# A change to a kernel

A Trainium2 kernel in Tile. Each change is traced through the code before it is run; then its result is given, and at the end why.

## The kernel

This version passes the check below. Parts that the changes do not touch are left out, as marked.

~~~python
import math
from collections import namedtuple
from contextlib import ExitStack
import concourse.bass as bass
import concourse.tile as tile
from concourse import bass_isa, mybir
from concourse.bass import ds
from concourse.masks import make_identity
F32 = mybir.dt.float32
I32 = mybir.dt.int32
BF16 = mybir.dt.bfloat16
AF = mybir.ActivationFunctionType
ALU = mybir.AluOpType
AX = mybir.AxisListType
PSUM = bass.MemoryType.PSUM
DRAM = bass.MemoryType.DRAM
P = 125
D = 256
# ... lines 19 to 22 left out
        self.tc, self.nc, self.N, self.E = tc, tc.nc, n, e
        self.NT = n // P
        assert self.NT * P == n
        self.groups = [(g, min(4, self.NT - g)) for g in range(0, self.NT, 4)]
        self.T = -(-e // 1024) * 8
        nc = self.nc
        self.ident = cpool.tile([128, 128], F32, name="ident")
        make_identity(nc, self.ident)
        self.ones_row = cpool.tile([1, 128], F32, name="ones_row")
        nc.vector.memset(self.ones_row, 1.0)
        self.ones_col = cpool.tile([128, 1], F32, name="ones_col")
# ... lines 34 to 36 left out
        self.bd = cpool.tile([128, 128], F32, name="bd")
# ... lines 38 to 40 left out
def pools(k, stack, sbuf=(), psum=()):
    out = []
    for name, bufs in sbuf:
        out.append(stack.enter_context(k.tc.tile_pool(name=name, bufs=bufs)))
    for name, bufs in psum:
        out.append(stack.enter_context(k.tc.tile_pool(name=name, bufs=bufs, space=PSUM)))
    return out
def load_w(k, pool, w, name):
    kk, m = w.shape
    t = pool.tile([128, kk // 128, m], F32, name=name, tag=name)
    k.nc.sync.dma_start(t, w.rearrange("(c p) m -> p c m", p=128))
    return t
def load_col(k, pool, b, name):
    m = b.shape[0]
    t = pool.tile([128, m // 128], F32, name=name, tag=name)
    k.nc.sync.dma_start(t, b.rearrange("(c p) -> p c", p=128))
    return t
def load_row(k, pool, b, name):
    m = b.shape[0]
    t = pool.tile([1, m], F32, name=name, tag=name)
    k.nc.sync.dma_start(t, b.rearrange("(a m) -> a m", a=1))
    return t
# ... lines 63 to 66 left out
    st = pool.tile([P, k.NT, 6], F32, name="ln_st", tag="ln_st")
# ... lines 68 to 79 left out
def ln_to_T(k, pool, pp, src, dstT, g=None, b=None, keep=None):
    nc = k.nc
    mv, rs = ln_stats(k, pool, src)
    for g0, ng in k.groups:
# ... lines 84 to 106 left out
        nc.tensor.matmul(ps, lhs(c), w(c), start=(c == 0), stop=(bias is None and c == n_chunks - 1))
# ... lines 108 to 111 left out
    nj = w1.shape[2] // 128
    for g0, ng in k.groups:
# ... lines 114 to 134 left out
        row = pp.tile([128, 512], F32, name="row", tag="row")
# ... lines 136 to 147 left out
    nc, N, T, E = k.nc, k.N, k.T, k.E
# ... lines 149 to 152 left out
    mult = keep.tile([128, T], F32, name="mult")
    spot = keep.tile([128, T], I32, name="spot")
    with ExitStack() as st:
        p1, wp, pp = pools(k, st, [("edge", 1), ("edge_w", 3)], [("edge_ps", 4)])
# ... lines 157 to 222 left out
    for ix, row in zip(index, rows):
# ... lines 224 to 230 left out
def after(k, ins, others):
    for other in others:
        k.tc.add_manual_dep(
            ins.ins, other.ins.name,
            mybir.DependencyInfo(mybir.DependencyClass.Sync, mybir.DependencyReason.DATA),
            reason="rows of the table",
        )
def l0_mix(k, x, a, y_out):
    nc, N, NT = k.nc, k.N, k.NT
    scale = 32.0 ** -0.25
    with ExitStack() as st:
        big, wts, wp, hp, pp, cx = pools(
            k, st, [("m_big", 1), ("m_w", 2), ("m_work", 2), ("m_hid", 2)], [("m_ps", 2), ("m_cx", 1)]
        )
        y = big.tile([P, NT, D], F32, name="y")
        for g0, ng in k.groups:
            nc.sync.dma_start(y[:, g0 : g0 + ng], tok(x)[:, g0 : g0 + ng])
        hT = big.tile([128, 2, N], F32, name="hT")
        kT = big.tile([128, 2, N], F32, name="kT")
# ... lines 250 to 349 left out
        for g0, ng in k.groups:
            nc.sync.dma_start(tok(y_out)[:, g0 : g0 + ng], y[:, g0 : g0 + ng])
def l0_conv(k, hT, counts, a, n):
    nc, N, NT = k.nc, k.N, k.NT
    with ExitStack() as st:
        big, wts = pools(k, st, [("c_big", 1), ("c_w", 1)])
        qT = big.tile([128, 2, N], F32, name="qT")
        kT = big.tile([128, 2, N], F32, name="kT")
# ... lines 358 to 425 left out
                        mx = wp.tile([P, 8], F32, name="mx", tag="mx")
# ... lines 427 to 459 left out
                        dg = wp.tile([P, P], F32, name="dg", tag="dg")
# ... lines 461 to 486 left out
    nc, NT = k.nc, k.NT
# ... lines 488 to 530 left out
SLOTS = [
    64, 44, 42, 40, 40, 38, 38, 36, 36, 36, 34, 34, 34, 32, 32, 32, 32, 30, 30, 30, 28, 28, 26, 26, 22
]
SUB = 8
Order = namedtuple("Order", "perm near base some slots bias fill")
def gather(k, out, table, index):
    return k.nc.gpsimd.indirect_dma_start(
        out=out, out_offset=None, in_=table,
        in_offset=bass.IndirectOffsetOnAxis(ap=index, axis=0),
    )
def node_order(k, dram, src, dst, keep, tmp, pp, over):
    nc, N, NT, T, E = k.nc, k.N, k.NT, k.T, k.E
    total = sum(SLOTS)
    NQ, NB = len(SLOTS), max(SLOTS)
# ... lines 545 to 547 left out
    base = keep.tile([128, NQ], I32, name="base")
    some = keep.tile([128, NQ], F32, name="some")
    slots = keep.tile([128, total], I32, name="slots")
    bias = keep.tile([128, total], F32, name="bias")
    lo = keep.tile([128, NQ], F32, name="lo")
    hi = keep.tile([128, NQ], F32, name="hi")
    at = keep.tile([128, NB], F32, name="at")
# ... lines 555 to 557 left out
    one, wp = tmp
    sd = one.tile([128, T + 1], I32, name="sd")
    nc.vector.memset(sd, N)
    rows = dst[0 : full * T].rearrange("(p t) -> p t", t=T)
# ... lines 562 to 565 left out
    last = dst[full * T : E].rearrange("(p t) -> p t", p=1)
# ... lines 567 to 571 left out
    ps = pp.tile([128, 512], F32, name="cps", tag="cps")
    nc.tensor.transpose(ps[:, :128], sf[:, 0:1].to_broadcast([128, 128]), k.ident)
    heads = one.tile([128, 128], F32, name="heads")
# ... lines 575 to 579 left out
    row = one.tile([P, NT], F32, name="row")
# ... lines 581 to 589 left out
    first = one.tile([P, NT], F32, name="first")
# ... lines 591 to 600 left out
    nc.vector.scalar_tensor_tensor(first, row, float(T), first, op0=ALU.mult, op1=ALU.add)
# ... lines 602 to 608 left out
    ps = pp.tile([128, 512], F32, name="cps", tag="cps")
# ... lines 610 to 615 left out
    nc.gpsimd.iota(
        at, pattern=[[1, NB]], base=0, channel_multiplier=0, allow_small_or_imprecise_dtypes=True
# ... lines 618 to 621 left out
        cls.unsqueeze(2).to_broadcast([P, NT, NB]), op=ALU.is_equal,
# ... lines 623 to 629 left out
    before = one.tile([P, NT + 1, NB], F32, name="before")
# ... lines 631 to 636 left out
        ps = pp.tile([128, 512], F32, name="cps", tag="cps")
# ... lines 638 to 643 left out
        ps = pp.tile([128, 512], F32, name="cps", tag="cps")
# ... lines 645 to 649 left out
    sums = [one.tile([P, NB], F32, name=f"sums{b}") for b in range(2)]
# ... lines 651 to 660 left out
        pos, pos, sums[b].unsqueeze(1).to_broadcast([P, NT, NB]), op=ALU.add
# ... lines 662 to 687 left out
    pl = one.tile([128, NQ, 4], F32, name="pl")
# ... lines 689 to 697 left out
    more = one.tile([128, NQ], F32, name="more")
    nc.vector.tensor_tensor(more, pl[:, :, 2], caps, op=ALU.is_gt)
    nc.vector.tensor_reduce(over[:, 1:2], more, axis=AX.X, op=ALU.max)
    nc.vector.tensor_scalar(some, pl[:, :, 2], 0.5, None, op0=ALU.is_gt)
    src1 = src.rearrange("(e one) -> e one", one=1)
    def fill(i):
        o, s = sum(SLOTS[:i]), SLOTS[i]
        gather(k, slots[:, o : o + s], src1, base[:, i : i + 1])
        b = bias[:, o : o + s]
        nc.vector.tensor_scalar(b, at[:, :s], lo[:, i : i + 1], None, op0=ALU.is_ge)
        nc.vector.scalar_tensor_tensor(
            b, at[:, :s], hi[:, i : i + 1], b, op0=ALU.is_lt, op1=ALU.mult
        )
        nc.vector.tensor_scalar(b, b, BIG, -BIG, op0=ALU.mult, op1=ALU.add)
    return Order(perm, near, base, some, slots, bias, fill)
def steps(ns):
    n = -(-ns // SUB)
    subs = [2 * (ns // 2 // n + (i < ns // 2 % n)) for i in range(n)]
    return [subs[i : i + 2] for i in range(0, n, 2)]
def by_slots(k, order, tabs, heads, scale, pl, edge=None, fill=None):
    nc = k.nc
    qtab, kvtab, gout = tabs
    gp, wp, po, ptag, pq = pl
    wide = 2 * SUB * heads
    d = D // heads
# ... lines 723 to 741 stand in the diff
        s0 = 0
        for c, subs in enumerate(st):
            S = sum(subs)
# ... lines 745 to 757 stand in the diff
                )
                nc.vector.tensor_reduce(
                    al[:, b0 : b0 + m], hv(kv[:, :m, :D]), axis=AX.X, op=ALU.add
                )
                bufs.append((b0, m, kv))
                b0 += m
            a2 = al[:, :S]
            ah = a2.rearrange("p s h -> p h s")
            nc.vector.tensor_tensor(
                a2, a2, order.bias[:, o + s0 : o + s0 + S].unsqueeze(2).to_broadcast([128, S, heads]),
                op=ALU.add,
            )
            nc.vector.tensor_reduce(mx[:, c], ah, axis=AX.X, op=ALU.max)
# ... lines 771 to 778 stand in the diff
            )
            acc = po.tile([128, 512], F32, name=ptag, tag=ptag)
            for b0, m, kv in bufs:
                v = hv(kv[:, :m, D:])
                nc.vector.tensor_tensor(
                    v, v, w3[:, b0 : b0 + m].unsqueeze(3).to_broadcast([128, m, heads, d]),
                    op=ALU.mult,
                )
                for j in range(m):
                    nc.tensor.matmul(
                        acc[:, :D], k.ident, kv[:, j, D:], start=(b0 + j == 0), stop=(b0 + j == S - 1)
                    )
            nc.scalar.copy(res[:, c], acc[:, :D])
            s0 += S
        top = wp.tile([128, heads], F32, name="top", tag="top")
        nc.vector.tensor_reduce(
            top, mx[:, :nC].rearrange("p c h -> p h c"), axis=AX.X, op=ALU.max
        )
        nc.vector.tensor_tensor(
            mx[:, :nC], mx[:, :nC], top.unsqueeze(1).to_broadcast([128, nC, heads]), op=ALU.subtract
        )
        nc.scalar.activation(mx[:, :nC], mx[:, :nC], AF.Exp, scale=scale)
        nc.vector.tensor_tensor(den[:, :nC], den[:, :nC], mx[:, :nC], op=ALU.mult)
        nc.vector.tensor_reduce(
            top, den[:, :nC].rearrange("p c h -> p h c"), axis=AX.X, op=ALU.add
# ... lines 804 to 810 stand in the diff
        r = hv(res[:, :nC])
        nc.vector.tensor_tensor(
            r, r, share.unsqueeze(3).to_broadcast([128, nC, heads, d]), op=ALU.mult
        )
        ps = po.tile([128, 512], F32, name=ptag, tag=ptag)
        for c in range(nC):
            nc.tensor.matmul(ps[:, :D], k.ident, res[:, c], start=(c == 0), stop=(c == nC - 1))
        o1 = wp.tile([128, D], F32, name="o1", tag="o1")
        nc.scalar.copy(o1, ps[:, :D])
        ins = nc.gpsimd.indirect_dma_start(
            out=gout, out_offset=bass.IndirectOffsetOnAxis(ap=order.perm[:, i : i + 1], axis=0),
            in_=o1, in_offset=None,
        )
        for other in sent:
            k.tc.declare_no_dep(ins.ins, other.ins, reason="rows of their own")
        sent.append(ins)
        o += ns
    return sent
def edge_tables(k, dram, n):
    return (
        dram.tile([k.N, D], F32, name=f"qtab{n}"),
        dram.tile([k.N, 2 * D], F32, name=f"kvtab{n}"),
        dram.tile([len(SLOTS) * 128, D], F32, name=f"gout{n}"),
# ... lines 834 to 844 left out
    for lo, m, tab in ((0, 2 * D, tabs[1]), (2 * D, D, tabs[0]), (3 * D, D, sktab)):
        for g0, ng in k.groups:
# ... lines 847 to 859 left out
def l0_conv_join(k, pw, wp, pp, hT, gout, sent, sktab, a, n):
    nc, N, NT = k.nc, k.N, k.NT
# ... lines 862 to 865 left out
    for g0, ng in k.groups:
# ... lines 867 to 872 left out
        for c in range(2):
            ch = slice(c * 128, c * 128 + 128)
# ... lines 875 to 892 left out
    for g0, ng in k.groups:
# ... lines 894 to 897 left out
def l0_gnn_slots(k, dram, order_of, a, y, pp, pq, fin):
    nc, N = k.nc, k.N
    pl = lambda st, *x: pools(k, st, x)
    for n in (1, 2):
        tabs = edge_tables(k, dram, n)
        sktab = dram.tile([N, D], F32, name=f"sktab{n}")
        with ExitStack() as st:
            big, pw, wp = pl(st, ("c_hT", 1), ("c_pw", 1), ("c_st", 1))
            hT = big.tile([128, 2, N], F32, name="hT")
            if n == 1:
                tmp = pl(st, ("n_one", 1), ("n_wk", 4))
                order = order_of(tmp, pp)
# ... lines 910 to 928 left out
    big, pw, wp = pl(fin, ("c_hT", 1), ("c_pw", 1), ("c_st", 2))
# ... lines 930 to 932 left out
def l0_mix_groups(k, dram, a, y, wts, one, wp, hp, pp):
    nc, N, NT = k.nc, k.N, k.NT
    scale = 32.0 ** -0.25
    NG = len(k.groups)
    ps_tile = lambda: pp.tile([128, 512], F32, name="mm", tag="mm")
    def norm_T(g0, ng, g, b):
        st = wp.tile([P, 4, 6], F32, name="ln_st", tag="ln_st")
# ... lines 940 to 956 left out
        for c in range(2):
# ... lines 958 to 962 left out
            nc.scalar.activation(
                hT[:, c, : ng * P], ps[:, : ng * P], AF.Identity,
                bias=b[:, c : c + 1], scale=g[:, c : c + 1],
# ... lines 966 to 969 left out
    for l in range(4):
        g1 = load_col(k, wts, a["ln1_g"][l], "g1")
# ... lines 972 to 988 left out
        for gi, (g0, ng) in enumerate(k.groups):
            w_ = ng * P
            hT = norm_T(g0, ng, g1, e1)
            kT = hp.tile([128, 2, 4 * P], F32, name="kT", tag="kT")
# ... lines 993 to 1042 left out
            qT = hp.tile([128, 2, 4 * P], F32, name="qT", tag="qT")
# ... lines 1044 to 1077 left out
        for gi, (g0, ng) in enumerate(k.groups):
            w_ = ng * P
            qT = hp.tile([128, 2, 4 * P], F32, name="qT", tag="qT")
# ... lines 1081 to 1106 left out
    nc, NT = k.nc, k.NT
    sub = lambda pre: {s[len(pre) :]: v for s, v in a.items() if s.startswith(pre)}
    with ExitStack() as st:
        wts, one, mwp, hp, pp, cp, pq = pools(
            k, st, [("m_w", 1), ("m_one", 1), ("m_work", 1), ("m_hid", 1)],
            [("m_ps", 4), ("c_ps", 2), ("c_qa", 2)],
        )
        for g0, ng in k.groups:
# ... lines 1115 to 1120 left out
        order, hT, wp = l0_gnn_slots(k, dram, order_of, sub("L0_gnn_"), y, cp, pq, st)
        l0_mix_groups(k, dram, sub("L0_mix_"), y, wts, one, mwp, hp, pp)
        for g0, ng in k.groups:
# ... lines 1124 to 1136 left out
    nc, NT, NE = k.nc, k.NT, 16
# ... lines 1138 to 1143 left out
    mx = [one.tile([P, NT], F32, name=f"mx{r}") for r in range(2)]
    at = one.tile([P, NT], F32, name="at")
    for r in range(2):
        nc.vector.tensor_reduce(mx[r], lg, axis=AX.X, op=ALU.max)
# ... lines 1148 to 1151 left out
        nc.vector.tensor_reduce(at, oh[r], axis=AX.X, op=ALU.min)
# ... lines 1153 to 1157 left out
    nc.vector.tensor_tensor(mx[1], mx[1], mx[0], op=ALU.subtract)
# ... lines 1159 to 1161 left out
    nc.vector.tensor_tensor(mx[1], mx[1], mx[0], op=ALU.mult)
    return oh, mx
def gate_logits(k, pp, one, xT, a):
    nc, NT, NE = k.nc, k.NT, 16
# ... lines 1166 to 1169 left out
        ps = pp.tile([128, 512], F32, name="o", tag="o")
# ... lines 1171 to 1175 left out
CAP = 512
def l0_ffn_routed(k, dram, xcur, a, over):
    nc, N, NT = k.nc, k.N, k.NT
    NE = 16
    ns = CAP // 128
# ... lines 1181 to 1183 left out
        big, one, wts, wp, hp, pp = pools(
            k, st, [("f_big", 1), ("f_one", 1), ("f_w", 3), ("f_wk", 3), ("f_hid", 2)], [("f_ps", 2)]
        )
# ... lines 1187 to 1192 left out
        xT = big.tile([128, 2, N], F32, name="xT")
        ln_to_T(k, wp, pp, xcur, xT, keep=acc)
        lg = gate_logits(k, pp, one, xT, a)
        oh, mx = top2(k, one, lg)
# ... lines 1197 to 1202 left out
        sel = one.tile([P, NT, NE], F32, name="sel")
        nc.vector.tensor_tensor(sel, oh[0], oh[1], op=ALU.add)
# ... lines 1205 to 1209 left out
        base = one.tile([P, NT + 1, NE], F32, name="base")
# ... lines 1211 to 1291 left out
    nc, NT = k.nc, k.NT
# ... lines 1293 to 1302 left out
def l0_ffn(k, xcur, a):
    nc, N, NT = k.nc, k.N, k.NT
    NE = 16
    with ExitStack() as st:
        big, one, wts, wp, hp, pp = pools(
            k, st, [("f_big", 1), ("f_one", 1), ("f_w", 2), ("f_wk", 2), ("f_hid", 2)], [("f_ps", 2)]
        )
        acc = big.tile([P, NT, D], F32, name="acc")
        xT = big.tile([128, 2, N], F32, name="xT")
        ln_to_T(k, wp, pp, xcur, xT, keep=acc)
# ... lines 1313 to 1317 left out
        oh, mx = top2(k, one, lg)
# ... lines 1319 to 1342 left out
    nc, tc, N, T = k.nc, k.tc, k.N, k.T
    amax = dram.tile([N + 128, 8], F32, name="amax")
    with ExitStack() as st:
        one, wp, pp = pools(k, st, [("s_one", 1), ("s_wk", 2)], [("s_ps", 2)])
# ... lines 1347 to 1364 left out
            row = pp.tile([128, 512], F32, name="row", tag="row")
# ... lines 1366 to 1400 left out
def l1_gnn(k, dram, xT, xcur, idx, dstc_d, edge_attr, a):
# ... lines 1402 to 1408 left out
    with ExitStack() as st:
# ... lines 1410 to 1415 left out
        weT = one.tile([64, D], F32, name="weT")
        nc.sync.dma_start(weT, a["We"])
        with ExitStack() as s2:
# ... lines 1419 to 1434 left out
            for g0, ng in k.groups:
                sq = wp.tile([P, 4, D], F32, name="sq", tag="sq")
# ... lines 1437 to 1455 left out
        with ExitStack() as s2:
            ep, gp, wp, pp = pools(
                k, s2, [("e_ea", 3), ("e_g", 4), ("e_wk", 3)], [("e_ps", 2)]
            )
            for t0 in range(0, T, 8):
                ea = ep.tile([128, 8, 64], F32, name="ea", tag="ea")
# ... lines 1462 to 1475 left out
                eaT = wp.tile([64, 8, 128], F32, name="eaT", tag="eaT")
# ... lines 1477 to 1485 left out
                for u2 in range(4):
                    t = t0 + 2 * u2
                    kv = gp.tile([128, 2, 2, D], F32, name="kv", tag="kv")
# ... lines 1489 to 1569 left out
        with ExitStack() as s2:
            (wp,) = pools(k, s2, [("r_wk", 2)])
            for i in range(NT):
# ... lines 1573 to 1581 left out
                nc.vector.reciprocal(den, den)
                num = parts[:, 0, :D].rearrange("p (h d) -> p h d", d=32)
                nc.vector.tensor_tensor(
                    num, num, den.unsqueeze(2).to_broadcast([P, 8, 32]), op=ALU.mult
                )
                nc.vector.tensor_tensor(xcur[:, i], xcur[:, i], parts[:, 0, :D], op=ALU.add)
def l1_gnn_slots(k, dram, xT, xcur, order, edge_attr, a):
    nc, N = k.nc, k.N
    tabs = edge_tables(k, dram, 3)
# ... lines 1591 to 1599 stand in the diff
            b4 = pw.tile([P, 3 * D], F32, name="b4")
            bs = load_row(k, pw, a["bskip"], "bs")
            for j, nm in enumerate(("k", "v", "q", "skip")):
                nc.sync.dma_start(
                    w4[:, :, j * D : j * D + D], a["W" + nm].rearrange("(c p) m -> p c m", p=128)
                )
                if j < 3:
                    nc.sync.dma_start(b4[:, j * D : j * D + D], a["b" + nm].partition_broadcast(P))
            for lo, m, tab in ((0, 2 * D, kvtab), (2 * D, D, qtab), (3 * D, D, None)):
                for g0, ng in k.groups:
                    t = wp.tile([P, 4, m], F32, name=f"st{m}", tag=f"st{m}")
                    for j in range(ng):
                        i = g0 + j
                        ps = pp.tile([128, 512], F32, name="mm", tag="mm")
                        row_matmul(
                            k, ps[:P, :m], lambda c: xT[:, c, i * P : i * P + P],
                            lambda c: w4[:, c, lo : lo + m], bs if tab is None else None, 2,
                        )
                        if tab is None:
                            nc.vector.tensor_tensor(xcur[:, i], ps[:P, :m], xcur[:, i], op=ALU.add)
                        else:
                            nc.vector.tensor_tensor(t[:, j], ps[:P, :m], b4[:, lo : lo + m], op=ALU.add)
                    if tab is not None:
                        nc.sync.dma_start(tok(tab)[:, g0 : g0 + ng], t[:, :ng])
        with ExitStack() as s2:
# ... lines 1625 to 1659 stand in the diff
                part = wp.tile([P, 4, D], F32, name="part", tag="part")
                ld = nc.sync.dma_start(part[:, :ng], tok(gout[0:N, :])[:, g0 : g0 + ng])
                after(k, ld, sent)
# ... lines 1663 to 1668 stand in the diff
    nm = wp.tile([P, 8], F32, name="un_nm", tag="un_nm")
    xs = wp.tile([P, 8, 32], F32, name="un_xs", tag="un_xs")
    nc.scalar.activation(xs[:, :n], x, AF.Copy, scale=scale)
    nc.vector.tensor_tensor(sq[:, :n], xs[:, :n], xs[:, :n], op=ALU.mult)
    nc.vector.tensor_reduce(nm[:, :n], sq[:, :n], axis=AX.X, op=ALU.add)
    nc.scalar.activation(nm[:, :n], nm[:, :n], AF.Sqrt)
    nc.vector.tensor_scalar_max(nm[:, :n], nm[:, :n], 1e-12)
    nc.vector.reciprocal(nm[:, :n], nm[:, :n])
    if isinstance(factor, float):
        nc.vector.tensor_scalar_mul(nm[:, :n], nm[:, :n], factor)
    else:
        nc.vector.tensor_tensor(nm[:, :n], nm[:, :n], factor, op=ALU.mult)
    nc.vector.tensor_tensor(
        w, xs[:, :n], nm[:, :n].unsqueeze(2).to_broadcast([P, n, 32]), op=ALU.mult
    )
def l1_mix(k, xT, xcur, a):
    nc, NT, N = k.nc, k.NT, k.N
    s = 32.0 ** 0.25
    W = 11 * 33
    with ExitStack() as st:
        one, wp = pools(k, st, [("q_one", 1), ("q_wk", 2)])
        wqkv = load_w(k, one, a["Wqkv"], "wqkv")
        bqkv = load_row(k, one, a["bqkv"], "bqkv")
        wpr = load_w(k, one, a["Wproj"], "wpr")
        bpr = load_row(k, one, a["bproj"], "bpr")
        temp = one.tile([P, 8], F32, name="temp")
        nc.sync.dma_start(temp, a["temperature"].rearrange("a h b c -> (a h b c)").partition_broadcast(P))
        nc.vector.tensor_scalar_mul(temp, temp, s)
        m2 = [one.tile([128, 3, W], F32, name=f"m2_{c}") for c in range(2)]
        m1 = [one.tile([128, 4, 33], F32, name=f"m1_{c}") for c in range(2)]
        m0 = one.tile([1, 8, 33], F32, name="m0")
# ... lines 1700 to 1703 left out
        with ExitStack() as s2:
            op, pp, pa = pools(k, s2, [("q_op", 2)], [("q_ps", 2), ("q_acc", 1)])
            for c in range(2):
                kvm = [pa.tile([128, 512], F32, name=f"kvm{b}", tag=f"kvm{b}") for b in range(3)]
                lin = pa.tile([128, 512], F32, name="lin", tag="lin")
                vsm = pa.tile([1, 512], F32, name="vsm", tag="vsm")
                for i in range(NT):
                    first, last = i == 0, i == NT - 1
                    ps = pp.tile([128, 2, 128], F32, name="mm", tag="mm")
                    for kv in range(2):
                        lo = D * (1 + kv) + c * 128
# ... lines 1715 to 1726 left out
                    for h in range(4):
# ... lines 1728 to 1732 left out
                        for b in range(3):
                            nc.tensor.matmul(
# ... lines 1735 to 1737 left out
                                tile_position=(0, h * 32),
# ... lines 1739 to 1750 left out
                nc.scalar.activation(
                    m0[:, c * 4 : c * 4 + 4].rearrange("p h e -> p (h e)"), vsm[:, :132], AF.Copy,
                    scale=s ** 4 / N,
                )
        with ExitStack() as s2:
            op, pp, pq = pools(k, s2, [("q_op2", 2)], [("q_ps2", 2), ("q_psq", 2)])
            for i in range(NT):
# ... lines 1758 to 1774 left out
                qT = wp.tile([128, 2, P], F32, name="qT", tag="qT")
                nc.scalar.copy(qT.rearrange("p c n -> p (c n)"), tp[:, : 2 * P])
                y = wp.tile([P, 8, 33], F32, name="y", tag="y")
                lin = pp.tile([128, 512], F32, name="mm", tag="mm")
# ... lines 1779 to 1789 left out
                for h in range(8):
                    c, hh = h // 4, h % 4
                    rows = slice(hh * 32, hh * 32 + 32)
                    r = pq.tile([P, 3, 512], F32, name="r", tag="r")
                    for b in range(3):
                        nc.tensor.matmul(
                            r[:, b, :W], qT[rows, c], m2[c][rows, b], start=True, stop=True,
                            tile_position=(hh * 32, 0),
                        )
                    pr = op.tile([P, 33, 33], F32, name="pr", tag="pr")
                    nc.vector.tensor_tensor(
                        pr.rearrange("p (b i) e -> p b i e", b=3),
                        r[:, :, :W].rearrange("p b (i e) -> p b i e", e=33),
                        qn[:, h].rearrange("p (b i) -> p b i", b=3).unsqueeze(3).to_broadcast(
# ... lines 1804 to 1810 left out
                y2 = y.rearrange("p h e -> p (h e)")
                nc.vector.tensor_tensor(y2, lin[:P, :264], y2, op=ALU.add)
                rn = wp.tile([P, 8, 1], F32, name="rn", tag="rn")
                nc.vector.reciprocal(rn, y[:, :, 0:1])
                z = wp.tile([P, 8, 32], F32, name="z", tag="z")
                nc.vector.tensor_tensor(z, y[:, :, 1:], rn.to_broadcast([P, 8, 32]), op=ALU.mult)
                tp = pp.tile([128, 512], F32, name="mm", tag="mm")
                for c in range(2):
                    nc.tensor.transpose(
                        tp[:, c * P : c * P + P],
                        z[:, c * 4 : c * 4 + 4].rearrange("p h d -> p (h d)"), k.ident[:P, :P],
                    )
                zT = wp.tile([128, 2, P], F32, name="zT", tag="zT")
                nc.scalar.copy(zT.rearrange("p c n -> p (c n)"), tp[:, : 2 * P])
# ... lines 1825 to 1830 stand in the diff
    kk = kk - 1 if kk > 1 else 1
    wrow = dram.tile([1, N], F32, name="wrow")
    with ExitStack() as st:
        big, one, wp, hp, pp = pools(
# ... lines 1835 to 1837 left out
        xT = big.tile([128, 2, N], F32, name="xT")
        w1 = load_w(k, one, a["w1"], "w1")
        w2 = load_w(k, one, a["w2"], "w2")
        b1 = load_col(k, one, a["b1"], "b1")
        b2 = load_row(k, one, a["b2"], "b2")
        wr = load_w(k, one, a["wr"], "wr")
        br = load_row(k, one, a["br"], "br")
        ln_to_T(k, wp, pp, xcur, xT, keep=xl)
# ... lines 1846 to 1848 left out
        for g0, ng in k.groups:
            cols = slice(g0 * P, (g0 + ng) * P)
            ps = pp.tile([128, 512], F32, name="tp", tag="tp")
            for c in range(2):
                nc.tensor.matmul(
                    ps[0:1, : ng * P], wr[:, c, :], xT[:, c, cols], start=(c == 0), stop=(c == 1)
# ... lines 1855 to 1870 left out
        for i in range(NT):
            wi = w[:, i : i + 1]
            spans = [(0, i * P, ALU.is_ge, ones), (i * P, N, ALU.is_gt, ones)]
            for b, (lo, hi, op, m) in enumerate(spans):
                if lo < hi:
                    nc.vector.scalar_tensor_tensor(
                        junk[:, lo:hi], all_w[:, lo:hi], wi, m[:, lo:hi], op0=op, op1=ALU.mult,
                        accum_out=cnt[:, i, b : b + 1],
                    )
            dgs = slice(i * P, i * P + P)
# ... lines 1881 to 1886 left out
        nc.vector.scalar_tensor_tensor(w, rank, kk - 0.5, w, op0=ALU.is_lt, op1=ALU.mult)
        def add(i, ps):
            nc.vector.scalar_tensor_tensor(
                xcur[:, i], ps, w[:, i : i + 1], xcur[:, i], op0=ALU.mult, op1=ALU.add
# ... lines 1891 to 1897 stand in the diff
        xT = big.tile([128, 2, k.N], F32, name="xT1")
# ... lines 1899 to 1907 stand in the diff
    sub = lambda pre: {s[len(pre) :]: v for s, v in a.items() if s.startswith(pre)}
    with ExitStack() as st:
        y_mix = dram.tile([k.N, D], F32, name="y_mix")
        with k.tc.tile_pool(name="spots", bufs=1) as keep:
            counts, idx, dstc = edge_prep(k, dram, keep, a["src"], a["dst"])
            l0_mix(k, a["x"], sub("L0_mix_"), y_mix)
        (xpool,) = pools(k, st, [("xcur", 1)])
        xcur = xpool.tile([P, k.NT, D], F32, name="xcur")
        conv = lambda hT, l: l0_conv(k, hT, counts, sub("L0_gnn_"), l)
        l0_gnn(k, a["x"], conv, y_mix, xcur)
        l0_ffn(k, xcur, sub("L0_ffn_"))
        layer1(
            k, dram, a, out, xcur,
            lambda xT, x, w: l1_gnn(k, dram, xT, x, idx, dstc, a["edge_attr_64"], w),
            lambda *_: None,
        )
def fast(k, dram, a, out, over, dump):
    sub = lambda pre: {s[len(pre) :]: v for s, v in a.items() if s.startswith(pre)}
    def show(name, xcur):
        if dump is not None and name in dump:
            k.nc.sync.dma_start(tok(dump[name]), xcur)
    with ExitStack() as st:
        keep, xpool = pools(k, st, [("order", 1), ("xcur", 1)])
        xcur = xpool.tile([P, k.NT, D], F32, name="xcur")
        order_of = lambda tmp, pp: node_order(
            k, dram, a["src"], a["dst"], keep, tmp, pp, over[:, 0:2]
        )
        order = layer0(k, dram, a["x"], order_of, a, xcur)
# ... lines 1936 to 1945 stand in the diff
    with ExitStack() as st:
        cpool = st.enter_context(tc.tile_pool(name="const", bufs=1))
        k = Ctx(tc, n, e, cpool)
        over = cpool.tile([128, 3], F32, name="over")
        nc.vector.memset(over, 0.0)
        with tc.tile_pool(name="scratch", bufs=1, space=DRAM) as dram:
# ... lines 1952 to 1956 left out
        flag = cpool.tile([128, 1], I32, name="flag")
        nc.vector.tensor_copy(flag, top)
        cond = nc.values_load(flag[0:1, 0:1], min_val=0, max_val=1)
        with tc.If(cond > 0):
            with tc.tile_pool(name="scratch_g", bufs=1, space=DRAM) as dram:
                general(k, dram, a, out)
_SKIP = ["L1_ffn_attention_mask"]
_TURN = ["We", "Wq", "Wk", "Wv", "Wskip", "Wqkv", "Wproj"]
# ... lines 1965 to 1990 left out
~~~

## The check

Each version is built for the chip and then run in the instruction-level simulator with its race detector on. The run must end, and the outputs must be finite and agree with the reference within bounds. A version can fail by a data race, a semaphore race, a deadlock, NaN or inf, wrong values, a read of memory that it has not written, or a refusal by the build. The simulator fills memory that was never written with NaN and refuses most reads of bytes that still belong to an earlier tile. Tile gives a tile its slot at its first write; tiles of one tag take their slots in the order in which the code first writes them, while other ready work may be reordered; a deadlock over slots is found when the kernel is built.

## Change 1, to the kernel above

~~~diff
--- before.py
+++ after.py
@@ -723,19 +723,22 @@
     hv = lambda t: t.rearrange("p s (h d) -> p s h d", d=d)
     sent = []
     o = 0
+    if edge is not None:
+        qq = pq.tile([128, 2, D], F32, name="qa", tag="qa")
     for i, ns in enumerate(SLOTS):
         st = steps(ns)
         nC = len(st)
         for t in range(3 * (i == 0) or 1) if fill is not None else ():
             if i + 2 * (i > 0) + t < len(SLOTS):
                 fill(i + 2 * (i > 0) + t)
-        qa = pq.tile([128, 512], F32, name="qa", tag="qa")
         q1 = wp.tile([128, D], F32, name="q1", tag="q1")
         gather(k, q1, qtab, order.near[:, i : i + 1])
-        q = qa[:, :D]
+        if edge is None:
+            qa = pq.tile([128, 512], F32, name="qa", tag="qa")
+            q = qa[:, :D]
+        else:
+            q = qq[:, i % 2]
         nc.scalar.copy(q, q1)
-        if edge is not None:
-            add_edges = edge(i, ns)
         mx = wp.tile([128, 4, heads], F32, name="mx", tag="mx")
         den = wp.tile([128, 4, heads], F32, name="den", tag="den")
         res = wp.tile([128, 4, D], F32, name="res", tag="res")
@@ -745,13 +748,15 @@
             al = wp.tile([128, 2 * SUB, heads], F32, name="al", tag="al")
             bufs = []
             b0 = 0
+            if edge is not None:
+                add_edges = edge(i, s0, S)
             for m in subs:
                 kv = gp.tile([128, SUB, 2 * D], F32, name="kv", tag="kv")
                 for j in range(m):
                     at = o + s0 + b0 + j
                     gather(k, kv[:, j], kvtab, order.slots[:, at : at + 1])
                 if edge is not None:
-                    add_edges(kv, s0 + b0, m)
+                    add_edges(kv, b0, m)
                 nc.vector.tensor_tensor(
                     kv[:, :m, :D], kv[:, :m, :D], q.unsqueeze(1).to_broadcast([128, m, D]),
                     op=ALU.mult,
@@ -771,8 +776,11 @@
             nc.vector.tensor_tensor(
                 a2, a2, mx[:, c].unsqueeze(1).to_broadcast([128, S, heads]), op=ALU.subtract
             )
-            lo = D + c * wide % D
-            w3 = qa[:, lo : lo + S * heads].rearrange("p (s h) -> p s h", h=heads)
+            if edge is None:
+                lo = D + c * wide % D
+                w3 = qa[:, lo : lo + S * heads].rearrange("p (s h) -> p s h", h=heads)
+            else:
+                w3 = a2
             nc.scalar.activation(w3, a2, AF.Exp, scale=scale)
             nc.vector.tensor_reduce(
                 den[:, c], w3.rearrange("p s h -> p h s"), axis=AX.X, op=ALU.add
@@ -804,7 +812,10 @@
         )
         nc.vector.reciprocal(top, top)
         nc.vector.tensor_scalar(top, top, order.some[:, i : i + 1], None, op0=ALU.mult)
-        share = qa[:, : nC * heads].rearrange("p (c h) -> p c h", h=heads)
+        if edge is None:
+            share = qa[:, : nC * heads].rearrange("p (c h) -> p c h", h=heads)
+        else:
+            share = mx[:, :nC]
         nc.vector.tensor_tensor(
             share, mx[:, :nC], top.unsqueeze(1).to_broadcast([128, nC, heads]), op=ALU.mult
         )
@@ -1591,9 +1602,10 @@
     qtab, kvtab, gout = tabs
     with ExitStack() as st:
         (one,) = pools(k, st, [("e_one", 1)])
-        weT = one.tile([128, D], F32, name="weT")
+        weT = one.tile([128, 2, D], F32, name="weT")
+        nc.gpsimd.memset(weT, 0.0)
         for b in range(2):
-            nc.sync.dma_start(weT[b * 64 : b * 64 + 64], a["We"])
+            nc.sync.dma_start(weT[b * 64 : b * 64 + 64, b], a["We"])
         with ExitStack() as s2:
             pw, wp, pp = pools(k, s2, [("e_pw", 1), ("e_st", 2)], [("e_pps", 4)])
             w4 = pw.tile([128, 2, 4 * D], F32, name="w4")
@@ -1625,35 +1637,35 @@
             ep, kp, gp, wp, pe, po, pq = pools(
                 k, s2,
                 [("e_ea", 2), ("e_k", 2), ("e_g", 4), ("e_wk", 2)],
-                [("e_pe", 2), ("e_po", 2), ("e_qa", 2)],
-            )
-            def edge(i, ns):
-                ea = ep.tile([128, max(SLOTS) * 64], F32, name="ea", tag="ea")
-                gather(k, ea[:, : ns * 64], edge_attr, order.base[:, i : i + 1])
-                def add_edges(kv, s0, m):
-                    for s1 in range(0, m, 4):
-                        nj = min(4, m - s1) // 2
-                        e = pe.tile([128, 2, 2, D], F32, name="e", tag="e")
-                        for j in range(nj):
-                            c0 = (s0 + s1 + 2 * j) * 64
-                            nc.tensor.transpose(e[:, 0, j, :128], ea[:, c0 : c0 + 128], k.ident)
-                        eaT = kp.tile([128, 2, 128], F32, name="eaT", tag="eaT")
-                        nc.scalar.copy(eaT[:, :nj], e[:, 0, :nj, :128])
-                        for j in range(nj):
-                            for b in range(2):
-                                half = slice(b * 64, b * 64 + 64)
-                                nc.tensor.matmul(
-                                    e[:, b, j], eaT[half, j], weT[half], start=True, stop=True
-                                )
-                        for lo in (0, D):
-                            t = kv[:, s1 : s1 + 2 * nj, lo : lo + D].rearrange(
-                                "p (j b) d -> p b j d", b=2
-                            )
-                            nc.vector.tensor_tensor(t, t, e[:, :, :nj], op=ALU.add)
+                [("e_pe", 2), ("e_po", 1), ("e_qa", 1)],
+            )
+            def edge(i, s0, S):
+                ea = ep.tile([128, 2 * SUB * 64], F32, name="ea", tag="ea")
+                at = order.base[:, i : i + 1]
+                if s0:
+                    at = wp.tile([128, 1], I32, name="eat", tag="eat")
+                    nc.vector.tensor_scalar(at, order.base[:, i : i + 1], s0, None, op0=ALU.add)
+                gather(k, ea[:, : S * 64], edge_attr, at)
+                def add_edges(kv, b0, m):
+                    for j in range(0, m, 2):
+                        c0 = (b0 + j) * 64
+                        e = pe.tile([128, 2, D], F32, name="e", tag="e")
+                        nc.tensor.transpose(e[:, 0, :128], ea[:, c0 : c0 + 128], k.ident)
+                        eaT = kp.tile([128, 128], F32, name="eaT", tag="eaT")
+                        nc.scalar.copy(eaT, e[:, 0, :128])
+                        nc.tensor.matmul(
+                            e.rearrange("p b d -> p (b d)"), eaT, weT.rearrange("p b d -> p (b d)"),
+                            start=True, stop=True,
+                        )
+                        t = kv[:, j : j + 2].rearrange("p s (t d) -> p s t d", d=D)
+                        nc.vector.tensor_tensor(
+                            t, t, e.unsqueeze(2).to_broadcast([128, 2, 2, D]), op=ALU.add
+                        )
                 return add_edges
             sent = by_slots(
                 k, order, tabs, 8, 1.0 / math.sqrt(32.0), (gp, wp, po, "acc", pq), edge
             )
+    def finish():
         with ExitStack() as s2:
             (wp,) = pools(k, s2, [("r_wk", 2)])
             for g0, ng in k.groups:
@@ -1663,6 +1675,7 @@
                 nc.vector.tensor_tensor(
                     xcur[:, g0 : g0 + ng], xcur[:, g0 : g0 + ng], part[:, :ng], op=ALU.add
                 )
+    return finish
 def unit(k, wp, x, n, w, scale, factor):
     nc = k.nc
     sq = wp.tile([P, 8, 32], F32, name="un_sq", tag="un_sq")
@@ -1825,6 +1838,225 @@
                 po = pp.tile([128, 512], F32, name="mm", tag="mm")
                 row_matmul(k, po[:P, :D], lambda ci: zT[:, ci], lambda ci: wpr[:, ci, :], bpr, 2)
                 nc.vector.tensor_tensor(xcur[:, i], po[:P, :D], xcur[:, i], op=ALU.add)
+def pair_tables(k, one, pp):
+    nc = k.nc
+    i2 = one.tile([128, 64], F32, name="i2")
+    for b in range(4):
+        r = slice(b * 32, b * 32 + 32)
+        for t in range(2):
+            nc.vector.tensor_copy(i2[r, t * 32 : t * 32 + 32], k.ident[r, r])
+    sel = one.tile([128, 496], F32, name="sel")
+    for d in range(1, 17):
+        w = 32 if d < 16 else 16
+        nc.vector.tensor_tensor(
+            sel[:, (d - 1) * 32 : (d - 1) * 32 + w], i2[:, :w], i2[:, d : d + w], op=ALU.add
+        )
+    neg = one.tile([128, 496], F32, name="neg")
+    nc.scalar.mul(neg, sel, -1.0)
+    selT = one.tile([128, 4, 32], F32, name="selT")
+    ps = pp.tile([128, 512], F32, name="w", tag="w")
+    for t in range(4):
+        f = min(128, 496 - t * 128)
+        nc.tensor.transpose(
+            ps[:f, t * 32 : t * 32 + 32], sel[0:32, t * 128 : t * 128 + f], k.ident[:32, :32]
+        )
+        nc.scalar.copy(selT[:f, t], ps[:f, t * 32 : t * 32 + 32])
+    return sel, neg, selT
+def l1_mix_pools(k, st):
+    return pools(
+        k, st, [("q_one", 1), ("q_wk", 2), ("q_x", 1), ("q_sq", 4)], [("q_ps", 2), ("q_a", 1), ("q_b", 1)]
+    )
+def l1_mix_pairs(k, xT, xcur, a, pl):
+    nc, NT, N = k.nc, k.NT, k.N
+    s = 32.0 ** 0.25
+    one, wp, xp, sp, pp, pa, pb = pl
+    ps_tile = lambda: pp.tile([128, 512], F32, name="w", tag="w")
+    wqkv = load_w(k, one, a["Wqkv"], "wqkv")
+    bcol = load_col(k, one, a["bqkv"], "bcol")
+    bv = one.tile([P, D], F32, name="bv")
+    nc.sync.dma_start(bv, a["bqkv"][2 * D : 3 * D].partition_broadcast(P))
+    wpr = load_w(k, one, a["Wproj"], "wpr")
+    bpr = load_row(k, one, a["bproj"], "bpr")
+    temp = one.tile([128, 2], F32, name="temp")
+    t8 = a["temperature"].rearrange("a h b c -> (a h b c)")
+    for h in range(8):
+        r = slice(h % 4 * 32, h % 4 * 32 + 32)
+        nc.scalar.dma_start(temp[r, h // 4 : h // 4 + 1], t8[h : h + 1].partition_broadcast(32))
+    nc.vector.tensor_scalar_mul(temp, temp, s)
+    nc.vector.tensor_scalar_mul(bcol[:, 0:2], bcol[:, 0:2], s)
+    sel, neg, selT = pair_tables(k, one, pp)
+    def unit_T(ch, g0, ng, scale, factor):
+        w_ = ng * P
+        ps = ps_tile()
+        for ci in range(2):
+            nc.tensor.matmul(
+                ps[:, :w_], wqkv[:, ci, ch * 128 : ch * 128 + 128],
+                xT[:, ci, g0 * P : g0 * P + w_], start=(ci == 0), stop=(ci == 1),
+            )
+        x = wp.tile([128, 4 * P], F32, name="x", tag="x")
+        nc.scalar.activation(
+            x[:, :w_], ps[:, :w_], AF.Identity, bias=bcol[:, ch : ch + 1], scale=scale
+        )
+        sq = sp.tile([128, 4 * P], F32, name="sq", tag="sq")
+        nc.scalar.activation(sq[:, :w_], x[:, :w_], AF.Square)
+        ps = ps_tile()
+        nc.tensor.matmul(ps[:, :w_], k.bd, sq[:, :w_], start=True, stop=True)
+        r = xp.tile([128, 4 * P], F32, name="r", tag="r")
+        nc.scalar.activation(r[:, :w_], ps[:, :w_], AF.Sqrt)
+        nc.vector.tensor_scalar_max(r[:, :w_], r[:, :w_], 1e-12)
+        nc.vector.reciprocal(r[:, :w_], r[:, :w_])
+        nc.vector.scalar_tensor_tensor(
+            x[:, :w_], x[:, :w_], factor, r[:, :w_], op0=ALU.mult, op1=ALU.mult
+        )
+        return x
+    for c in range(2):
+        pairs = pa.tile([128, 512], F32, name="pairs", tag="pairs")
+        mom = pb.tile([128, 512], F32, name="mom", tag="mom")
+        for g0, ng in k.groups:
+            kT = unit_T(2 + c, g0, ng, 1.0, s)
+            for j in range(ng):
+                i = g0 + j
+                first, last = i == 0, i == NT - 1
+                tk = slice(j * P, j * P + P)
+                ps = ps_tile()
+                for ci in range(2):
+                    nc.tensor.matmul(
+                        ps[:P, :128], xT[:, ci, i * P : i * P + P],
+                        wqkv[:, ci, 2 * D + c * 128 : 2 * D + c * 128 + 128],
+                        start=(ci == 0), stop=(ci == 1),
+                    )
+                kv = wp.tile([P, 257], F32, name="kvt", tag="kvt")
+                k2 = wp.tile([P, 128], F32, name="k2", tag="k2")
+                v = kv[:, 128:256]
+                nc.vector.memset(kv[:, 256:], 1.0)
+                nc.vector.tensor_tensor(v, ps[:P, :128], bv[:, c * 128 : c * 128 + 128], op=ALU.add)
+                ps = ps_tile()
+                nc.tensor.transpose(ps[:P, :128], kT[:, tk], k.ident)
+                nc.scalar.copy(kv[:, :128], ps[:P, :128])
+                nc.scalar.activation(k2, ps[:P, :128], AF.Square)
+                m0 = nc.tensor.matmul(
+                    mom[:, :257], kv[:, :128], kv, start=first, stop=last, skip_group_check=True
+                )
+                m1 = nc.tensor.matmul(
+                    mom[:, 257:385], k2, v, start=False, stop=last, skip_group_check=True
+                )
+                m2 = nc.tensor.matmul(
+                    mom[:, 385:386], v, k.ones_col[:P], start=False, stop=last, skip_group_check=True
+                )
+                if first:
+                    after(k, m1, [m0])
+                    after(k, m2, [m0])
+                for h in range(4):
+                    rows = slice(h * 32, h * 32 + 32)
+                    ps = ps_tile()
+                    nc.tensor.matmul(
+                        ps[:P, :496], kT[rows, tk], sel[rows], start=True, stop=True,
+                        tile_position=(h * 32, 0),
+                    )
+                    sq = sp.tile([128, 4 * P], F32, name="sq", tag="sq")
+                    nc.scalar.activation(sq[:P, :496], ps[:P, :496], AF.Square)
+                    nc.tensor.matmul(
+                        pairs[rows, :496], v[:, rows], sq[:P, :496], start=first, stop=last,
+                        skip_group_check=True, tile_position=(0, h * 32),
+                    )
+        pm = xp.tile([128, 496], F32, name="pm", tag="pm")
+        nc.scalar.copy(pm, pairs[:, :496])
+        gs = xp.tile([128, 128], F32, name="gs", tag="gs")
+        nc.vector.scalar_tensor_tensor(gs, mom[:, :128], 0.5 / N, k.bd, op0=ALU.mult, op1=ALU.mult)
+        lin = xp.tile([128, 128], F32, name="lin", tag="lin")
+        nc.vector.scalar_tensor_tensor(
+            lin, mom[:, 128:256], s * s / N, k.bd, op0=ALU.mult, op1=ALU.mult
+        )
+        kc = xp.tile([128, 1], F32, name="kc", tag="kc")
+        nc.vector.tensor_scalar_mul(kc, mom[:, 256:257], s * s / N)
+        rd = xp.tile([128, 128], F32, name="rd", tag="rd")
+        nc.vector.tensor_copy(rd, mom[:, 257:385])
+        vc = xp.tile([128, 1], F32, name="vc", tag="vc")
+        nc.vector.tensor_scalar_mul(vc, mom[:, 385:386], s ** 4 / N)
+        wf = xp.tile([128, 4, 128], F32, name="wf", tag="wf")
+        for t in range(4):
+            f = min(128, 496 - t * 128)
+            fs = slice(t * 128, t * 128 + f)
+            ps = ps_tile()
+            m0 = nc.tensor.matmul(
+                ps[:f, :128], pm[:, fs], k.ident, start=True, stop=False, skip_group_check=True
+            )
+            for h in range(4):
+                rows = slice(h * 32, h * 32 + 32)
+                m1 = nc.tensor.matmul(
+                    ps[:f, rows], neg[rows, fs], rd[rows, rows], start=False, stop=True,
+                    skip_group_check=True, tile_position=(h * 32, 0),
+                )
+                after(k, m1, [m0])
+            nc.scalar.activation(wf[:f, t], ps[:f, :128], AF.Copy, scale=0.25 / N)
+        ps = ps_tile()
+        for h in range(4):
+            rows = slice(h * 32, h * 32 + 32)
+            for t in range(4):
+                f = min(128, 496 - t * 128)
+                nc.tensor.matmul(
+                    ps[rows, rows], selT[:f, t], wf[:f, t, rows], start=(t == 0), stop=(t == 3),
+                    skip_group_check=True, tile_position=(0, h * 32),
+                )
+        dg = xp.tile([128, 128], F32, name="dg", tag="dg")
+        nc.vector.memset(dg, 0.0)
+        for h in range(4):
+            rows = slice(h * 32, h * 32 + 32)
+            nc.vector.scalar_tensor_tensor(
+                dg[rows, rows], rd[rows, rows], 0.5 / N, ps[rows, rows],
+                op0=ALU.mult, op1=ALU.subtract,
+            )
+        for g0, ng in k.groups:
+            w_ = ng * P
+            qT = unit_T(c, g0, ng, s, temp[:, c : c + 1])
+            ps = ps_tile()
+            nc.tensor.matmul(ps[:, :w_], gs, qT[:, :w_], start=True, stop=True)
+            u = wp.tile([128, 4 * P], F32, name="u", tag="u")
+            nc.vector.scalar_tensor_tensor(
+                u[:, :w_], ps[:, :w_], kc, qT[:, :w_], op0=ALU.add, op1=ALU.mult
+            )
+            ps = ps_tile()
+            nc.tensor.matmul(ps[:, :w_], k.bd, u[:, :w_], start=True, stop=True)
+            nc.vector.tensor_scalar_add(u[:, :w_], ps[:, :w_], s ** 4)
+            nc.vector.reciprocal(u[:, :w_], u[:, :w_])
+            q2 = sp.tile([128, 4 * P], F32, name="sq", tag="sq")
+            nc.scalar.activation(q2[:, :w_], qT[:, :w_], AF.Square)
+            y = pa.tile([128, 512], F32, name="pairs", tag="pairs")
+            y0 = nc.tensor.matmul(
+                y[:, :w_], lin, qT[:, :w_], start=True, stop=False, skip_group_check=True
+            )
+            y1 = nc.tensor.matmul(
+                y[:, :w_], dg, q2[:, :w_], start=False, stop=False, skip_group_check=True
+            )
+            after(k, y1, [y0])
+            for t in range(4):
+                f = min(128, 496 - t * 128)
+                for h in range(4):
+                    rows = slice(h * 32, h * 32 + 32)
+                    ps = ps_tile()
+                    nc.tensor.matmul(
+                        ps[:f, :w_], sel[rows, t * 128 : t * 128 + f], qT[rows, :w_],
+                        start=True, stop=True, tile_position=(h * 32, 0),
+                    )
+                    sq = sp.tile([128, 4 * P], F32, name="sq", tag="sq")
+                    nc.scalar.activation(sq[:f, :w_], ps[:f, :w_], AF.Square)
+                    y2 = nc.tensor.matmul(
+                        y[rows, :w_], wf[:f, t, rows], sq[:f, :w_], start=False, stop=(t == 3),
+                        skip_group_check=True, tile_position=(0, h * 32),
+                    )
+                    after(k, y2, [y1])
+            z = wp.tile([128, 4 * P], F32, name="z", tag="z")
+            nc.vector.scalar_tensor_tensor(
+                z[:, :w_], y[:, :w_], vc, u[:, :w_], op0=ALU.add, op1=ALU.mult
+            )
+            for j in range(ng):
+                ps = ps_tile()
+                nc.tensor.matmul(
+                    ps[:P, :D], z[:, j * P : j * P + P], wpr[:, c], start=True, stop=(c == 1)
+                )
+                if c == 0:
+                    nc.tensor.matmul(ps[:P, :D], k.ones_row[:, :P], bpr, start=False, stop=True)
+                nc.vector.tensor_tensor(xcur[:, g0 + j], ps[:P, :D], xcur[:, g0 + j], op=ALU.add)
 def l1_ffn(k, dram, xcur, a, out):
     nc, NT, N = k.nc, k.NT, k.N
     kk = max(1, int(0.5 * N))
@@ -1891,7 +2123,7 @@
             )
             nc.sync.dma_start(tok(out)[:, i], xcur[:, i])
         mlp(k, hp, pp, xT, w1, b1, w2, b2, AF.Gelu_apprx_tanh, add)
-def layer1(k, dram, a, out, xcur, gnn, show):
+def layer1(k, dram, a, out, xcur, order, show):
     sub = lambda pre: {s[len(pre) :]: v for s, v in a.items() if s.startswith(pre)}
     with ExitStack() as s2:
         (big,) = pools(k, s2, [("l1_xT", 1)])
@@ -1899,9 +2131,15 @@
         with ExitStack() as s3:
             wp, pp = pools(k, s3, [("l1_w", 2)], [("l1_ps", 2)])
             ln_to_T(k, wp, pp, xcur, xT)
-        gnn(xT, xcur, sub("L1_gnn_"))
-        show("g1", xcur)
-        l1_mix(k, xT, xcur, sub("L1_mix_"))
+        if isinstance(order, Order):
+            with ExitStack() as s3:
+                pl = l1_mix_pools(k, s3)
+                finish = l1_gnn_slots(k, dram, xT, xcur, order, a["edge_attr_64"], sub("L1_gnn_"))
+                l1_mix_pairs(k, xT, xcur, sub("L1_mix_"), pl)
+            finish()
+        else:
+            order(xT, xcur, sub("L1_gnn_"))
+            l1_mix(k, xT, xcur, sub("L1_mix_"))
     show("x3", xcur)
     l1_ffn(k, dram, xcur, sub("L1_ffn_"), out)
 def general(k, dram, a, out):
@@ -1936,10 +2174,7 @@
         show("x1", xcur)
         l0_ffn_routed(k, dram, xcur, sub("L0_ffn_"), over[:, 2:3])
         show("x2", xcur)
-        layer1(
-            k, dram, a, out, xcur,
-            lambda xT, x, w: l1_gnn_slots(k, dram, xT, x, order, a["edge_attr_64"], w), show,
-        )
+        layer1(k, dram, a, out, xcur, order, show)
 def gps_kernel(tc, a, out, dump=None):
     n, e = a["x"].shape[0], a["src"].shape[0]
     nc = tc.nc
~~~

### Trace

**Step 1. The hunks.**
- `by_slots`, head: with `edge`, one PSUM tile `qq` [128, 2, D] (tag `qa`) replaces `qa`, and `q = qq[:, i % 2]`.
- `edge(i, s0, S)` is called once per step, and `add_edges` takes `b0`.
- With `edge`, `w3 = a2` and `share = mx[:, :nC]`, both in place in SBUF.
- `weT` becomes [128, 2, D], block-diagonal after a GpSimd memset.
- Edge pools: `e_pe` 2, `e_po` 1, `e_qa` 1; `ea` holds 16 slots, `e` is [128, 2, D], new I32 tile `eat`.
- The join moves into `finish()`.
- New `pair_tables`, `l1_mix_pools`, `l1_mix_pairs`: PSUM tags `w` (2), `pairs` (1), `mom` (1).
- `layer1` opens the mix pools around `l1_gnn_slots`; `fast` passes `order`.

**Step 2. PSUM banks.** The mix pools hold 2 + 1 + 1 = 4 banks of [128, 512] fp32. Inside them `e_pps` takes 4, which makes 8, and it closes before the edge pools open. `e` is 2·256·4 = 2048 bytes, one bank, times 2; `acc` is 1; `qq` is 1. That is again 4 + 4 = 8, which fits exactly. With `e_po` at 1, `acc` is released by `nc.scalar.copy(res[:, c], acc[:, :D])` before the next tile of the tag is written, so no slot cycle forms.

**Step 3. `qq` and the in-place tiles.** Trip 0 writes `qq[:, 0]`, trip 1 `qq[:, 1]`, trip 24 `qq[:, 0]`, each by `nc.scalar.copy(q, q1)` before the VectorE multiply reads it. Both halves share one bank. Is the ScalarE write a conflict with the VectorE read of the other half? Both belong to one tile, and Tile serializes two engines on one bank of a tile. `w3 = a2` is an exact in-place activation, and `share` aliases `mx` element for element. Each instruction keeps at most one PSUM input.

**Step 4. The edge path.** `steps(64)` gives n = 8, eight subs of 8, four steps of S = 16, with s0 = 0, 16, 32, 48. `steps(22)` gives subs 8, 8, 6, so S = 16 and then 6. `ea[:, : S * 64]` is at most 1024 columns, the tile's width. For b0 = 8, j = 6, c0 = 896 and the read ends at 1024. The rows gathered are `base + s0` up to `base + ns`, the range of the old single gather. The matmul writes 512 columns, one bank, after `nc.scalar.copy(eaT, e[:, 0, :128])` has read the transpose. Rows 0–63 of `eaT` meet block 0 of `weT` and rows 64–127 block 1, with zeros elsewhere from the memset, so `e[:, b]` is slot j + b. The broadcast operand has three free dimensions. Nothing fails here.

**Step 5. `finish()`.** It opens its own `ExitStack` after the mix pools close and reads `gout` with `after(k, ld, sent)`. `l1_mix_pairs` reads `xT` and only adds into `xcur`, so the order of the additions changes rounding alone.

**Step 6. `pair_tables`.** `i2[r]` holds two copies of a 32×32 identity, and all 128 rows are written. Fifteen blocks of 32 and one of 16 fill 496 columns; for d = 16 the read is `i2[:, 16:32]`. The transposes take f = 128, 128, 128, 112, and later reads use `selT[:f, t]` and `wf[:f, t]` only.

**Step 7. `mom` and `pairs`.** `m0` with `start=first` writes 128 partitions. The Trainium skill, PSUM — Partial Sum Buffer, states that the first flag clears the written-bits of the whole bank on the quadrants written, and that later groups on disjoint columns then overwrite. `m1` (columns 257–384) and `m2` (385) follow `m0` through `after`, so trip 0 overwrites and later trips add. `pairs[rows]` starts once per quadrant h = 0..3, and quadrants are independent. `kv[:, 256:]` is set by its memset and `v` by the add. The write of `k.ones_col` and the fill of `k.bd` stand in lines left out.

**Step 8. The `wf` loop.** For each t one tile is taken, `ps = ps_tile()`. `m0` writes `ps[:f, :128]`. Then four matmuls run:

`ps[:f, rows], neg[rows, fs], rd[rows, rows], start=False, ... tile_position=(h * 32, 0)`

| h | row tile | operand partitions | output |
|---|---|---|---|
| 0 | (0, 0) | 0–31 | partitions 0..f−1, columns 0–31 |
| 1 | (32, 0) | 32–63 | the same partitions, columns 32–63 |
| 3 | (96, 0) | 96–127 | the same partitions, columns 96–127 |

All four write the same bank and the same quadrants from four different row tiles. What orders them against each other? `after(k, m1, [m0])` ties each one to `m0` only. Their columns are disjoint, so no data dependency joins h to h + 1, and Tile gives two TensorE instructions queue order only, which does not suffice across row tiles. The Trainium skill, TensorE: Matmul & The Clock Gate, states that matmuls of distinct row groups run concurrently, starting a few nanoseconds apart. The PSUM page states that two TensorE writes from different row tiles into one bank and quadrant collide, and that software has to keep them apart. None of the four waits for another. This is a PSUM bank conflict, first at c = 0, t = 0, on every schedule.

**Step 9. The other tiled matmuls.** In the pairs loop and the query loop each row-tiled matmul is preceded by its own `ps = ps_tile()`; two live tiles lie in different banks, and a reused slot waits for the `Square` that reads it. `dg`'s matmuls into `ps[rows, rows]` and `y2` into `y[rows]` use `(0, h * 32)`, column tiles on separate quadrants, which may share a bank. `y2` adds onto bits set by `y0`, ordered through `y1`.

**Step 10. Slots and the projection.** `q2` takes one of four `sq` slots and is freed by `y1`, which precedes `y2`. `y` takes the `pairs` slot after `pm` is copied out, and the second `pairs` follows the last `z`. No cycle appears. For c = 0 the bias matmul closes the group, and for c = 1 `stop=(c == 1)` does.

**Step 11. SBUF.** The mix pools add roughly 65 KiB per partition while `ea` shrinks from 2·16 KiB to 2·4 KiB. The sizes of `xcur` and `xT` depend on N, which is not printed, so the total cannot be formed.

**Step 12. Weighing.** The certain fault is step 8: four row-tiled writes into one bank with no order among them. A refusal for SBUF space would come earlier, but it is only possible, and the printed lines do not show it. Wrong values from the new algebra could only be seen at the end of a run. The forecast is a PSUM bank conflict reported by the race detector in the `wf` loop.

Verdict before the run: it fails with a data race (chance of passing: 14 in 100).

### Result

The version failed with a data race.

~~~text
PsumBankConflict: PSUM bank conflict (core 0): PE WRITE(w_30852) and the earlier PE WRITE(w_30852) both use PSUM bank 0, partitions 0-31, and nothing orders them: the earlier instruction is PE instruction #7312 and engine PE is only synchronized with PE instructions through #7306. PSUM collision: two Tensor Engine matmuls from different row tiles (stationary operands at SBUF partitions 0 and 32, tiling mode 32x128) write the same PSUM bank quadrant (partitions 0-127 and 0-127) without ordering. The PE array runs different row tiles of one tiling mode concurrently; on trn2 this is NRT error 1004 (PSUM_COLLISION) at 4 or more fp32 columns per matmul and silently wrong sums at 1-2 columns.
Prior Instruction I-30854 :  PE Matmult out=[dt.float32@w_30852_set:[[512, 128], [1, 32]]] in=[dt.float32@rd_30847_set:[[128, 32], [1, 32]], dt.float32@neg_29877_set:[[496, 32], [1, 128]]] start_tensor_calc=False stop_tensor_calc=True tile_size=(32, 128) tile_position=(0, 0) 
Current Instruction I-30855 :  PE Matmult out=[dt.float32@w_30852_set+32:[[512, 128], [1, 32]]] in=[dt.float32@rd_30847_set+4128:[[128, 32], [1, 32]], dt.float32@neg_29877_set+15872:[[496, 32], [1, 128]]] start_tensor_calc=False stop_tensor_calc=True tile_size=(32, 128) tile_position=(32, 0) 
~~~

## Trying a fix

Step 8 found this: I-30854 and I-30855 are h = 0 and h = 1 on `w_30852`, row tiles 0 and 32. Order, one row tile or separate banks would repair it; masking `rd` with `k.bd` lets one 128-row matmul do all heads. Step 9's matmuls need no change.

~~~diff
--- before.py
+++ after.py
@@ -1971,5 +1971,5 @@
         nc.vector.tensor_scalar_mul(kc, mom[:, 256:257], s * s / N)
         rd = xp.tile([128, 128], F32, name="rd", tag="rd")
-        nc.vector.tensor_copy(rd, mom[:, 257:385])
+        nc.vector.tensor_tensor(rd, mom[:, 257:385], k.bd, op=ALU.mult)
         vc = xp.tile([128, 1], F32, name="vc", tag="vc")
         nc.vector.tensor_scalar_mul(vc, mom[:, 385:386], s ** 4 / N)
@@ -1979,14 +1979,6 @@
             fs = slice(t * 128, t * 128 + f)
             ps = ps_tile()
-            m0 = nc.tensor.matmul(
-                ps[:f, :128], pm[:, fs], k.ident, start=True, stop=False, skip_group_check=True
-            )
-            for h in range(4):
-                rows = slice(h * 32, h * 32 + 32)
-                m1 = nc.tensor.matmul(
-                    ps[:f, rows], neg[rows, fs], rd[rows, rows], start=False, stop=True,
-                    skip_group_check=True, tile_position=(h * 32, 0),
-                )
-                after(k, m1, [m0])
+            nc.tensor.matmul(ps[:f, :128], pm[:, fs], k.ident, start=True, stop=False)
+            nc.tensor.matmul(ps[:f, :128], neg[:, fs], rd, start=False, stop=True)
             nc.scalar.activation(wf[:f, t], ps[:f, :128], AF.Copy, scale=0.25 / N)
         ps = ps_tile()
~~~

Both matmuls now use the full array and the same output, so queue order suffices and no second row tile writes the bank. Masked `rd` is zero between heads and unchanged inside them, provided `k.bd` holds block-diagonal ones, as its use in `gs` and the norms makes likely. `dg` reads only the diagonal blocks. No tile or bank is added. The query loop and `finish()` could still hide a fault, which keeps some doubt. Chance of passing: 81 in 100.

The patched version passed the check.

The pass confirms that the race is gone and that values and slots hold in the simulator; the patched version was not run on a chip. The patch cures the fault: every write to `ps` there uses one row tile. It puts one matmul on the full array in place of the four row-tiled ones and drops `after(k, m1, [m0])`, leaving the pair to queue order. Neither hunk ran alone, and the try rested on the left-out fill of `k.bd`.

## Why change 1 failed

The deciding rule stands in the message and in the Trainium skill, PSUM — Partial Sum Buffer: different row tiles must not write one bank and quadrant at once. By the message, a trn2 chip would meet the fault too, as NRT error 1004, since each of these matmuls writes 32 columns (not run). Before the change `l1_mix` took `r = pq.tile([P, 3, 512], ...)` anew for each h, so the row tiles of different heads wrote separate live tiles, or waited for the readers of a reused slot.

The trace in hindsight. The forecast was right, and step 8 decided it with the real cause. One figure is false, though nothing turned on it: step 11 puts the mix pools at roughly 65 KiB per partition, but their printed tiles times their buffer counts come to 46,176 bytes before padding, about 45 KiB. The result settles step 11's open doubt: the build found SBUF space, since the failing version ran as far as I-30855. The patched version leaves the lines of steps 2 to 6, 9 and 10 as they were, so its pass shows no fault in those lines, in the simulator only. Step 7 rested on left-out lines for `k.ones_col` and `k.bd`. Step 3's ordering of the two `qq` halves rested on Tile's handling of one bank, not on a line of the kernel.

To carry over. Where a change issues matmuls from different row tiles of one tiling mode, check that any two that write one PSUM bank and quadrant are ordered against each other. An order against a common earlier matmul, and disjoint output columns in one bank and quadrant, do not keep them apart.
